# A change to a kernel

A Trainium2 kernel in raw Bass. Each change is traced through the code before it is run; then its result is given, and at the end why.

## The inputs

From the reference program:

~~~python
kernel_name = 'mk_audio_tower_d1_tok_audfeat512_r4_c4c472'
~~~

The reference program's inputs, by name, type and shape:

~~~text
x: float32 [32, 125, 23]
L0_tok_W: float32 [128, 115]
L0_tok_b: float32 [128]
L0_tok_gamma: float32 [128]
L0_tok_beta: float32 [128]
L0_attn_edge_index: int32 [2, 8192]
L0_attn_edge_attr: float32 [8192, 3]
L0_attn_q_w: float32 [128, 128]
L0_attn_q_b: float32 [128]
L0_attn_k_w: float32 [128, 128]
L0_attn_k_b: float32 [128]
L0_attn_v_w: float32 [128, 128]
L0_attn_v_b: float32 [128]
L0_attn_o_w: float32 [128, 128]
L0_attn_o_b: float32 [128]
L0_attn_eb_w: float32 [8, 3]
L0_attn_eb_b: float32 [8]
L0_ffn_Wr: float32 [128, 8]
L0_ffn_br: float32 [8]
L0_ffn_W1: float32 [8, 128, 512]
L0_ffn_b1: float32 [8, 512]
L0_ffn_W2: float32 [8, 512, 128]
L0_ffn_b2: float32 [8, 128]
~~~

## The kernel

This version passes the check below. Parts that the changes do not touch are left out, as marked.

~~~python
from contextlib import ExitStack
import numpy as np
import concourse.bass as bass
from concourse import mybir
F32 = mybir.dt.float32
BF16 = mybir.dt.bfloat16
I32 = mybir.dt.int32
ALU = mybir.AluOpType
ACT = mybir.ActivationFunctionType
AX = mybir.AxisListType
EPS = 1e-5
B, TF, DI = 32, 125, 23
CTX = 5
L = TF - CTX + 1
N = B * L
D = 128
H, HD = 8, 16
HB = 32
HG = 4
SEG = (L - 1) // 4
RUN = (SEG + CTX) * DI
CH = 4 * L
NCH = N // CH
PL = 2 * L
NP = B // 2
NEDGE = 8192
EF = NEDGE // 128
EG = 8
E, F = 8, 512
FC = F // 128
NT = (N + E * 127) // 128
RING = 8
NOROW = 8192
CAP = 4352
XT = NT - -(-N // 128)
WX = E + D + 1
ROW = 2 * D + 2
GROUPS = tuple((b, 4) for b in range(0, B // 2, 4)) + tuple((b, 2) for b in range(B // 2, B, 2))
NG = len(GROUPS)
def build(nc, x, tok_W, tok_b, gamma, beta, edge_index, edge_attr, q_w, q_b, k_w, k_b, v_w, v_b, o_w, o_b,
          eb_w, eb_b, Wr, br, W1, b1, W2, b2, out):
    with ExitStack() as ctx:
        def sb(name, shape, dt=F32):
            return ctx.enter_context(nc.sbuf_tensor(name, shape, dt))
        def sem(name):
            return ctx.enter_context(nc.semaphore(name))
        region_d = nc.dram_tensor("region_d", [E * CAP + XT * 128, ROW], F32, kind="Internal").ap()
        psS = ctx.enter_context(nc.psum_tensor("psS", [128, 4, 512], F32))
        psO = ctx.enter_context(nc.psum_tensor("psO", [128, 512], F32))
        psU = ctx.enter_context(nc.psum_tensor("psU", [128, 512], F32))
        psB = ctx.enter_context(nc.psum_tensor("psB", [128, 2, 512], F32))
        banks = [psS[:, 0, :], psS[:, 1, :], psS[:, 2, :], psS[:, 3, :], psO[:, :], psU[:, :],
                 psB[:, 0, :], psB[:, 1, :]]
        ident = sb("ident", [128, 128])
        before = sb("before", [128, 128], BF16)
        ones_bf = sb("ones_bf", [128, 128], BF16)
        slot_iota = sb("slot_iota", [128, 128], BF16)
        rank8 = sb("rank8", [128, E])
        tile_starts = sb("tile_starts", [1, B - 1])
        tile_iota = sb("tile_iota", [1, NT])
        tile_rows = sb("tile_rows", [1, NT])
        idX = sb("idX", [128, WX])
        owX = sb("owX", [128, WX])
        base_row = sb("base_row", [1, 4, E], BF16)
        ones_e = sb("ones_e", [1, E])
        pads = sb("pads", [128, ROW])
        col_iota = sb("col_iota", [128, EF * EG])
        minus_half = sb("minus_half", [128, 2])
        tokW_sb = sb("tokW_sb", [128, CTX * DI])
        tokWT = sb("tokWT", [128, 128])
        proj_in = sb("proj_in", [128, 4, D])
        qwT = sb("qwT", [128, H * HB])
        kwT = sb("kwT", [128, H * HB])
        vwT = sb("vwT", [128, D])
# ... lines 75 to 79 left out
        col3 = sb("col3", [128, 5])
        ob_bc = sb("ob_bc", [128, WX])
        br_bc = sb("br_bc", [128, E])
        ebw_bc = sb("ebw_bc", [128, 3 * H])
        ebb_bc = sb("ebb_bc", [128, H])
# ... lines 85 to 114 left out
        h0T = sb("h0T", [128, PL])
        h0k = sb("h0k", [128, 2, WX])
        sq1 = sb("sq1", [128, 2, D])
        sq2 = sb("sq2", [128, 2, D])
# ... lines 119 to 126 left out
        V = sb("V", [128, 2, 2, H, HB])
        nmax = sb("nmax", [128, 128])
        PT = sb("PT", [128, 2, HG, 2, L])
        OTs = sb("OTs", [128, 2, L])
        rden = sb("rden", [128, H])
        on = sb("on", [128, D])
        oT = sb("oT", [128, L])
        ss2 = sb("ss2", [128, 4])
        var2 = sb("var2", [128, 4])
        rs2 = sb("rs2", [128, 4])
        rows = sb("rows", [128, B, E + ROW])
        lg = sb("lg", [128, 8, E])
# ... lines 139 to 142 left out
        seen = sb("seen", [128, NG + 1, E], BF16)
# ... lines 144 to 150 left out
        dlim = sb("dlim", [1, 2, E])
# ... lines 152 to 176 left out
        s_S, s_half, s_nT, s_ST, s_PV, s_bT, s_OT, s_P = map(sem, "s_S s_half s_nT s_ST s_PV s_bT s_OT s_P".split())
        s_h0, s_xn_T, s_k, s_q, s_V = map(sem, "s_h0 s_xn_T s_k s_q s_V".split())
        s_max, s_rd, s_on, s_qm, s_h1, s_sq2, s_x2 = map(sem, "s_max s_rd s_on s_qm s_h1 s_sq2 s_x2".split())
        s_kT, s_Vs, s_lg, s_sq1 = map(sem, "s_kT s_Vs s_lg s_sq1".split())
        s_exp, s_OTs, s_oT, s_h0T, s_h0k, s_xT, s_qs = map(sem, "s_exp s_OTs s_oT s_h0T s_h0k s_xT s_qs".split())
        s_v1, s_r1, s_xn, s_h0b, s_v2, s_r2 = map(sem, "s_v1 s_r1 s_xn s_h0b s_v2 s_r2".split())
        s_top = sem("s_top")
        r_oh, r_sum, r_seen, r_rank, r_pick, r_pos, r_cnt, r_chain, r_eid, r_row, r_again, r_mask, f_si = map(
            sem, "r_oh r_sum r_seen r_rank r_pick r_pos r_cnt r_chain r_eid r_row r_again r_mask f_si".split())
# ... lines 186 to 192 left out
        N_CONST = 20
        N_COLS, N_ROWS = 5, 4
        STEPS = B + 6
        def ranked(g):
            b0, nb = GROUPS[g]
            return b0 + nb + 4
        def scatter_step(b):
            g = next(n for n, (b0, nb) in enumerate(GROUPS) if b0 <= b < b0 + nb)
            return ranked(g) + 1 + b - GROUPS[g][0]
        def has(t, back, n=B):
            return 0 <= t - back < n
        psJ = psS[:, :, :].rearrange("p b (h n) -> p (b h) n", n=256)
        def score_set(t):
            return psJ[0:L, t % 2 * HG:t % 2 * HG + HG, :].rearrange("p j (a n) -> p j a n", a=2)[:, :, :, 0:L]
        block = ctx.enter_context(nc.Block())
        @block.sync
        def _(sp):
# ... lines 210 to 217 left out
            for n, v in enumerate((q_b, k_b)):
                sp.dma_start(qk_row[0:1, n, :].rearrange("p (h c) -> p h c", c=HB)[:, :, 0:HD],
                             v.rearrange("(a h c) -> a h c", a=1, c=HD)).then_inc(l_qkb, 16)
            for t, v in ((br_bc, br), (ebb_bc, eb_b)):
                sp.dma_start(t[:, :], v.partition_broadcast(128)).then_inc(l_rows, 16)
# ... lines 223 to 230 left out
            sp.dma_start(region_d[0:E * CAP, :].rearrange("(e r) c -> r e c", r=CAP)[0:128, :, :],
                         pads[:, :].unsqueeze(1).to_broadcast([128, E, ROW])).then_inc(d_pads, 16)
            sp.dma_start(region_d[E * CAP:E * CAP + XT * 128, :].rearrange("(n r) c -> r n c", r=128),
                         pads[:, :].unsqueeze(1).to_broadcast([128, XT, ROW])).then_inc(d_pads, 16)
            sp.wait_ge(d_rows, 16 * B)
            sp.wait_ge(d_pads, 32)
# ... lines 237 to 244 left out
        def _(pool):
            pool.memset(qk_row[:, :, :], 0.0).then_inc(s_rowset, 1)
            pool.wait_ge(s_rowset, 1)
            pool.memset(qk_row[:, 0, :].rearrange("p (h c) -> p h c", c=HB)[:, :, HD:HD + 1], 4.0).then_inc(s_rowset, 1)
            for g in range(2):
                pool.memset(qk_row[:, 1, g * 128:(g + 1) * 128].rearrange("p (h c) -> p h c", c=HB)[:, :, HD + 1 + g:HD + 2 + g],
                            1.0).then_inc(s_rowset, 1)
            pool.memset(ident[:, :], 0.0).then_inc(s_const, 1)
            pool.memset(before[:, :], 1.0).then_inc(s_const, 1)
            pool.memset(ones_bf[:, :], 1.0).then_inc(s_const, 1)
            pool.memset(ones_e[:, :], 1.0).then_inc(s_const, 1)
            pool.memset(minus_half[:, :], -0.5).then_inc(s_const, 1)
            pool.memset(qwT[:, :], 0.0).then_inc(s_const, 1)
            pool.memset(kwT[:, :], 0.0).then_inc(s_const, 1)
            pool.memset(bias_pad[:, :], 0.0).then_inc(s_const, 1)
            pool.memset(V[:, :, :, :, HD + 1:HB], 0.0).then_inc(s_const, 1)
            pool.memset(V[:, :, :, :, HD:HD + 1], 1.0).then_inc(s_const, 1)
            pool.memset(idX[:, E + D:WX], 1.0 / D).then_inc(s_const, 1)
            pool.memset(nmax[:, :], 0.0).then_inc(s_const, 1)
            fl = dict(allow_small_or_imprecise_dtypes=True)
# ... lines 265 to 282 left out
            pool.iota(part0[:, :], pattern=[[0, 1]], base=0, channel_multiplier=1, **fl).then_inc(s_colio, 1)
            pool.memset(seen[:, 0, :], 0.0).then_inc(s_colio, 1)
            pool.iota(base_e[:, :], pattern=[[CAP, E]], base=0, channel_multiplier=0, **fl).then_inc(s_colio, 1)
            pool.memset(lim[:, E:E + 1], float(E * CAP + XT * 128)).then_inc(s_colio, 1)
# ... lines 287 to 290 left out
            pool.wait_ge(a_var, 1)
            pool.tensor_scalar(bn_r[:, 0:1], bn_mv[:, 1:2], 1.0, EPS, ALU.mult, ALU.add).then_inc(a_pool, 1)
            pool.wait_ge(a_pool, 1)
            pool.tensor_tensor(bn_r[:, 1:2], bn_r[:, 0:1], minus_half[:, 0:1], ALU.pow).then_inc(a_rstd, 1)
# ... lines 295 to 297 left out
            def norm1_first(p):
                pool.wait_ge(s_sq1, 2 * p + 2)
                pool.tensor_scalar(var1[0:L, :], ss1[0:L, :], 1.0 / D, EPS, ALU.mult, ALU.add).then_inc(s_v1, 1)
                if p > 0:
                    pool.wait_ge(s_xn, 2 * p)
                pool.wait_ge(s_v1, p + 1)
                pool.tensor_tensor(rs1[0:L, :], var1[0:L, :], minus_half[0:L, :], ALU.pow).then_inc(s_r1, 1)
                if p > 0:
                    pool.wait_ge(s_xn_T, p)
                pool.wait_ge(s_r1, p + 1)
                pool.tensor_scalar(xn[0:L, 0, :], h0k[0:L, 0, E:E + D], rs1[0:L, 0:1], 0.0, ALU.mult, ALU.add).then_inc(s_xn, 1)
            def norm1_second(p):
                pool.tensor_scalar(xn[0:L, 1, :], h0k[0:L, 1, E:E + D], rs1[0:L, 1:2], 0.0, ALU.mult, ALU.add).then_inc(s_xn, 1)
                pool.wait_ge(a_ob, 1)
                pool.tensor_tensor(rows[0:L, 2 * p:2 * p + 2, 0:WX], h0k[0:L, :, :],
                                   ob_bc[0:L, :].unsqueeze(1).to_broadcast([L, 2, WX]), ALU.add).then_inc(s_h0b, 1)
            def rstd2(b):
                c = slice(b % 4, b % 4 + 1)
                pool.wait_ge(s_sq2, b + 1)
                pool.tensor_scalar(var2[0:L, c], ss2[0:L, c], 1.0 / D, EPS, ALU.mult, ALU.add).then_inc(s_v2, 1)
                pool.wait_ge(s_v2, b + 1)
                if b >= 4:
                    pool.wait_ge(s_x2, b - 3)
                    pool.wait_ge(s_lg, b - 3)
                pool.tensor_tensor(rs2[0:L, c], var2[0:L, c], minus_half[0:L, 0:1], ALU.pow).then_inc(s_r2, 1)
            def scatter_rows(b):
                g = next(n for n, (b0, nb) in enumerate(GROUPS) if b0 <= b < b0 + nb)
                pool.wait_ge(r_pos, g + 1)
                pool.wait_ge(s_x2, b + 1)
                pool.indirect_dma_start(region_d, bass.IndirectOffsetOnAxis(pos[0:L, b:b + 1], 0), rows[0:L, b, E:E + ROW], None,
                                        bounds_check=E * CAP - 1, oob_is_err=False).then_inc(d_rows, 16)
# ... lines 329 to 357 left out
        def _(act):
# ... lines 359 to 375 left out
            def batch_norm(p):
                if p > 0:
                    act.wait_ge(s_h0, p)
                act.activation(h0T[:, :], yT[:, p * PL:(p + 1) * PL], ACT.Identity, bias=bn_ac[:, 1:2],
                               scale=bn_ac[:, 0:1]).then_inc(s_h0T, 1)
            def h0_copy(p, bank):
                act.wait_ge(s_h0, p + 1)
                if p > 0:
                    act.wait_ge(s_h0b, p)
                act.activation(h0k[0:L, :, :], bank[0:L, 0:2 * WX].rearrange("p (k d) -> p k d", k=2),
                               ACT.Identity).then_inc(s_h0k, 1)
            def xT_copy(p, bank):
                act.wait_ge(s_xn_T, p + 1)
                if p >= 2:
                    act.wait_ge(s_V, p - 1)
                act.activation(xT[:, p % 2, :], bank[:, 0:PL], ACT.Identity).then_inc(s_xT, 1)
            def q_copy(p, bank):
                act.wait_ge(s_q, p + 1)
                for g in range(2):
                    act.activation(qT[:, p % 2, g, :], bank[:, g * PL:(g + 1) * PL], ACT.Identity,
                                   bias=qk_col[:, g:g + 1], scale=0.25).then_inc(s_qs, 1)
            def v_copy(p, bank):
                act.wait_ge(s_V, p + 1)
                if p >= 2:
                    act.wait_ge(s_PV, 2 * p - 2)
                act.activation(V[0:L, p % 2, :, :, 0:HD], bank[0:L, 0:2 * D].rearrange("p (k h c) -> p k h c", k=2, c=HD),
                               ACT.Identity).then_inc(s_Vs, 1)
# ... lines 403 to 414 left out
            for t in range(STEPS):
# ... lines 416 to 424 left out
                if has(t, 4):
                    b = t - 4
                    act.wait_ge(s_r2, b + 1)
                    act.activation(rows[0:L, b, WX:WX + D], rows[0:L, b, E:E + D], ACT.Identity,
                                   scale=rs2[0:L, b % 4:b % 4 + 1]).then_inc(s_x2, 1)
                if has(t, 1):
                    act.wait_ge(s_ST, t)
# ... lines 432 to 434 left out
                if has(t, 2):
                    act.wait_ge(s_OT, t - 1)
                    act.activation(oT[:, :], psO[:, 256:256 + L], ACT.Identity).then_inc(s_oT, 1)
                if even and p < NP:
                    v_copy(p, psB[:, 1, :])
# ... lines 440 to 443 left out
            def W1_copy(s):
                e = act.value_load(eid[0:1, s:s + 1], min_val=0, max_val=E - 1)
                if s >= 2:
                    act.wait_ge(f_L1, s - 1)
                act.activation(W1_tile[:, s % 2, :], W1_sb[:, bass.ds(e * F, F)], ACT.Identity).then_inc(f_w1, 1)
                return e
            def xgT_copy(s):
                act.wait_ge(f_Xt, s + 1)
                if s >= 2:
                    act.wait_ge(f_L1, s - 1)
                act.activation(xgT[:, s % 2, :], psB[:, s % 2, 0:128], ACT.Identity).then_inc(f_xT, 1)
            act.wait_ge(f_b1, 1)
            act.activation(b1T[:, :], psS[:, 2, 0:E * FC], ACT.Identity).then_inc(f_b1T, 1)
# ... lines 457 to 474 left out
        def _(dve):
            links = [0]
            def link(ins, chain=a_chain, count=links):
                count[0] += 1
                ins.then_inc(chain, 1)
                dve.wait_ge(chain, count[0])
# ... lines 481 to 487 left out
            dve.scalar_tensor_tensor(out=key[:, :], in0=edge_f[:, 1, :], scalar=1.0, in1=edge_v[:, :],
                                     op0=ALU.add, op1=ALU.mult).then_inc(a_keyed, 1)
            dve.wait_ge(s_power, 2)
            link(dve.tensor_copy(power[:, 1, :].bitcast(I32), power[:, 0, :]))
# ... lines 492 to 497 left out
            def target_onehots(c):
                dve.tensor_tensor(target1h[:, 8 * c:8 * c + 8, :],
                                  slot_iota[:, 1:L + 1].unsqueeze(1).to_broadcast([128, 8, L]),
                                  keyT[:, 8 * c:8 * c + 8].unsqueeze(2).to_broadcast([128, 8, L]),
                                  ALU.is_equal).then_inc(a_1h, 1)
# ... lines 503 to 505 left out
            for n, w in enumerate((qwT, kwT)):
                dve.tensor_copy(w[:, :].rearrange("p (h c) -> p h c", c=HB)[:, :, 0:HD],
                                banks[1][:, n * D:(n + 1) * D].rearrange("p (h c) -> p h c", c=HD)).then_inc(a_wts, 1)
            dve.tensor_copy(vwT[:, :], banks[1][:, 2 * D:3 * D]).then_inc(a_wts, 1)
            target_onehots(2)
            dve.wait_ge(a_bias, 1)
            dve.wait_ge(a_wrc, 1)
            dve.tensor_scalar(qk_col[:, 0:2], banks[2][:, 0:2], 0.25, None, ALU.mult).then_inc(a_wts, 1)
            dve.tensor_copy(qk_col[:, 2:4], banks[2][:, 2:4]).then_inc(a_wts, 1)
            dve.tensor_copy(idX[:, 0:E], banks[2][:, 8:8 + E]).then_inc(a_wts, 1)
# ... lines 516 to 524 left out
            dve.wait_ge(l_cols, 16 * N_COLS)
            dve.tensor_copy(vb_mat[:, :], col3[:, 3:4].to_broadcast([128, D])).then_inc(a_vbm, 1)
            dve.tensor_copy(ob_mat[:, :], col3[:, 4:5].to_broadcast([128, D])).then_inc(a_vbm, 1)
            dve.wait_ge(a_owp, 1)
            dve.tensor_copy(owX[:, :], banks[4][:, 0:WX]).then_inc(a_owx, 1)
            dve.wait_ge(a_rstd, 1)
            dve.wait_ge(l_cols, 16 * N_COLS)
            link(dve.tensor_tensor(bn_ac[:, 0:1], bn_r[:, 1:2], col3[:, 1:2], ALU.mult))
            link(dve.tensor_tensor(bn_r[:, 0:1], bn_mv[:, 0:1], bn_ac[:, 0:1], ALU.mult))
            dve.tensor_tensor(bn_ac[:, 1:2], col3[:, 2:3], bn_r[:, 0:1], ALU.subtract).then_inc(a_ac, 1)
            bits = banks[3][0:L, 0:EF * EG]
            dve.wait_ge(a_bits, 1)
            dve.wait_ge(s_colio, 1)
            link(dve.scalar_tensor_tensor(out=col_hit[0:L, :], in0=bits, scalar=0.0, in1=col_iota[0:L, :],
                                          op0=ALU.is_gt, op1=ALU.mult))
            link(dve.tensor_reduce(found[0:L, 0:1], col_hit[0:L, :], AX.X, ALU.max))
            link(dve.scalar_tensor_tensor(out=picked[0:L, :], in0=col_iota[0:L, :], scalar=found[0:L, 0:1], in1=bits,
                                          op0=ALU.is_equal, op1=ALU.mult, accum_out=found[0:L, 1:2]))
            link(dve.tensor_scalar(found[0:L, 2:3].bitcast(I32), found[0:L, 1:2].bitcast(I32), 23, None,
                                   ALU.arith_shift_right))
            link(dve.tensor_copy(last[0:L, 0:1], found[0:L, 2:3].bitcast(I32)))
            link(dve.scalar_tensor_tensor(out=last[0:L, 0:1], in0=found[0:L, 0:1], scalar=float(128 // EG),
                                          in1=last[0:L, 0:1], op0=ALU.mult, op1=ALU.add))
            link(dve.tensor_scalar(last[0:L, 1:2], found[0:L, 0:1], 0.0, None, ALU.is_gt))
            dve.tensor_scalar(last_i[0:L, :], last[0:L, 0:1], -127.0 - 128 // EG, 0.0, ALU.add, ALU.max).then_inc(a_lasti, 1)
            def squares1(p):
                dve.wait_ge(s_h0k, p + 1)
                if p > 0:
                    dve.wait_ge(s_v1, p)
                    dve.wait_ge(s_sq1, 2 * p)
                for k in range(2):
                    dve.scalar_tensor_tensor(out=sq1[0:L, k, :], in0=h0k[0:L, k, E:E + D], scalar=1.0, in1=h0k[0:L, k, E:E + D],
                                             op0=ALU.mult, op1=ALU.mult, accum_out=ss1[0:L, k:k + 1]).then_inc(s_sq1, 1)
            dve.wait_ge(a_vbo, 1)
            dve.tensor_copy(ob_bc[0:L, :], banks[5][0:L, 256:256 + WX]).then_inc(a_ob, 1)
            squares1(0)
            squares1(1)
            dve.wait_ge(l_attr, 16)
            dve.wait_ge(l_rows, 16 * N_ROWS)
            for n in range(3):
                link(dve.scalar_tensor_tensor(
                    out=ebias[0:L, :], in0=ebw_bc[0:L, :].rearrange("p (h k) -> p h k", k=3)[:, :, n],
                    scalar=attr[0:L, n:n + 1], in1=(ebb_bc if n == 0 else ebias)[0:L, :], op0=ALU.mult, op1=ALU.add))
            dve.tensor_scalar(bias_pad[0:L, :].rearrange("p (h c) -> p h c", c=HB)[:, :, HD], ebias[0:L, :],
                              last[0:L, 1:2], None, ALU.mult).then_inc(a_bpad, 1)
            dve.wait_ge(a_biasT, 1)
            for g in range(2):
                ins = dve.tensor_scalar(addK[:, g, :], banks[5][:, g * 128:g * 128 + L], qk_col[:, 2 + g:3 + g], None, ALU.add)
            ins.then_inc(a_addk, 1)
            dve.wait_ge(a_addk, 1)
            def k_copy(p):
                dve.wait_ge(s_k, p + 1)
                if p >= 2:
                    dve.wait_ge(s_ST, 2 * p - 2)
                dve.tensor_tensor(kT[:, p % 2, :, :].rearrange("p g (k m) -> p g k m", m=L),
                                  psB[:, 0, 0:2 * PL].rearrange("p (g k m) -> p g k m", g=2, m=L),
                                  addK[:, :, :].unsqueeze(2).to_broadcast([128, 2, 2, L]), ALU.add).then_inc(s_kT, 1)
            def expert_max(g):
                b0, nb = GROUPS[g]
                v = b0 % 8
                dve.wait_ge(s_lg, b0 + nb)
                dve.tensor_reduce(top[0:L, 0, 0:nb], lg[0:L, v:v + nb, :], AX.X, ALU.max).then_inc(s_top, 1)
                dve.wait_ge(s_top, 4 * g + 1)
                dve.tensor_tensor(eq[0:L, 0, 0:nb, :], lg[0:L, v:v + nb, :],
                                  top[0:L, 0, 0:nb].unsqueeze(2).to_broadcast([L, nb, E]), ALU.is_equal).then_inc(s_top, 1)
            def expert_rank(g):
                b0, nb = GROUPS[g]
                dve.wait_ge(s_top, 4 * g + 2)
                dve.tensor_tensor(eq[0:L, 1, 0:nb, :], eq[0:L, 0, 0:nb, :],
                                  rank8[0:L, :].unsqueeze(1).to_broadcast([L, nb, E]), ALU.mult).then_inc(s_top, 1)
                dve.wait_ge(s_top, 4 * g + 3)
                dve.tensor_reduce(top[0:L, 1, 0:nb], eq[0:L, 1, 0:nb, :], AX.X, ALU.max).then_inc(s_top, 1)
            def expert_onehot(g):
                b0, nb = GROUPS[g]
                dve.wait_ge(s_top, 4 * g + 4)
                dve.tensor_tensor(oh_bf[0:L, b0:b0 + nb, :], rank8[0:L, :].unsqueeze(1).to_broadcast([L, nb, E]),
                                  top[0:L, 1, 0:nb].unsqueeze(2).to_broadcast([L, nb, E]), ALU.is_equal).then_inc(r_oh, 1)
            def expert_seen(g):
                b0, nb = GROUPS[g]
                dve.wait_ge(r_oh, g + 1)
                with nc.allow_low_precision("whole numbers up to 32"):
                    dve.tensor_reduce(oh_sum[0:L, :], oh_bf[0:L, b0:b0 + nb, :].rearrange("p b e -> p e b"), AX.X,
                                      ALU.add).then_inc(r_sum, 1)
                dve.wait_ge(r_sum, g + 1)
                dve.tensor_tensor(seen[0:L, g + 1, :], seen[0:L, g, :], oh_sum[0:L, :], ALU.add).then_inc(r_seen, 1)
            def row_places(g):
                b0, nb = GROUPS[g]
                dve.wait_ge(r_rank, g + 1)
                dve.tensor_tensor(picked_row[0:L, 0:nb, :], psU[0:L, 416:416 + nb * E].rearrange("p (b e) -> p b e", e=E),
                                  oh_bf[0:L, b0:b0 + nb, :], ALU.mult).then_inc(r_pick, 1)
                dve.wait_ge(r_pick, g + 1)
                with nc.allow_low_precision("whole numbers"):
                    dve.tensor_reduce(pos[0:L, b0:b0 + nb], picked_row[0:L, 0:nb, :], AX.X, ALU.add).then_inc(r_pos, 1)
            k_copy(0)
            squares1(2)
            for t in range(STEPS):
                p, even = t // 2, t % 2 == 0
                if has(t, 3):
                    b = t - 3
                    dve.wait_ge(s_P, b + 1)
                    dve.wait_ge(s_h0b, b // 2 + 1)
                    dve.tensor_tensor(rows[0:L, b, 0:WX], psU[0:L, 128:128 + WX], rows[0:L, b, 0:WX], ALU.add).then_inc(s_h1, 1)
                for g in range(NG):
                    if ranked(g) + 1 == t:
                        row_places(g)
                if has(t, 4):
                    b = t - 4
                    dve.wait_ge(s_r2, b + 1)
                    dve.scalar_tensor_tensor(out=lg[0:L, b % 8, :], in0=rows[0:L, b, 0:E], scalar=rs2[0:L, b % 4:b % 4 + 1],
                                             in1=br_bc[0:L, :], op0=ALU.mult, op1=ALU.add).then_inc(s_lg, 1)
                for g in range(NG):
                    if ranked(g) == t:
                        expert_onehot(g)
                if has(t, 2):
                    dve.wait_ge(s_bT, t - 1)
                    o17 = psU[0:L, 272:272 + H * (HD + 1)].rearrange("p (h c) -> p h c", h=H)
                    dve.reciprocal(rden[0:L, :], o17[:, :, HD]).then_inc(s_rd, 1)
                    dve.wait_ge(s_rd, t - 1)
                    dve.tensor_tensor(on[0:L, :].rearrange("p (h c) -> p h c", c=HD), o17[:, :, 0:HD],
                                      rden[0:L, :].unsqueeze(2).to_broadcast([L, H, HD]), ALU.mult).then_inc(s_on, 1)
                if has(t, 0):
                    dve.wait_ge(s_S, t + 1)
                    dve.tensor_reduce(nmax[0:L, :].rearrange("p (j c) -> p j c", c=HB)[:, :, HD + 1:HD + 3], score_set(t),
                                      AX.X, ALU.max, negate=True).then_inc(s_max, 1)
                if has(t, 3):
                    b = t - 3
                    dve.wait_ge(s_h1, b + 1)
                    if b >= 2:
                        dve.wait_ge(s_sq2, b - 1)
                    if b >= 4:
                        dve.wait_ge(s_v2, b - 3)
                    dve.scalar_tensor_tensor(out=sq2[0:L, b % 2, :], in0=rows[0:L, b, E:E + D], scalar=1.0, in1=rows[0:L, b, E:E + D],
                                             op0=ALU.mult, op1=ALU.mult, accum_out=ss2[0:L, b % 4:b % 4 + 1]).then_inc(s_sq2, 1)
                if has(t, 0):
                    if t > 0:
                        dve.wait_ge(s_ST, t)
                    dve.wait_ge(s_nT, t + 1)
                    dve.tensor_tensor(qm[:, :, :], qT[:, p % 2, :, t % 2 * L:t % 2 * L + L],
                                      psU[:, 0:L].unsqueeze(1).to_broadcast([128, 2, L]), ALU.add).then_inc(s_qm, 1)
                if even and p + 1 < NP:
                    k_copy(p + 1)
                if not even and p + 3 < NP:
                    squares1(p + 3)
                for g in range(NG):
                    if ranked(g) - 1 == t:
                        expert_max(g)
                        expert_rank(g)
                    if ranked(g) == t:
                        expert_seen(g)
            rl = [0]
            def rlink(ins):
                link(ins, r_chain, rl)
            dve.wait_ge(r_cnt, 1)
            ne, tiles, skip = (cnt[0:1, n, :] for n in range(3))
            dve.tensor_copy(ne, psU[0:1, 0:E]).then_inc(r_chain, 1)
            rl[0] += 1
            dve.tensor_scalar(dlim[0:1, 0, :], psU[0:1, 0:E], -128.0, 0.0, ALU.add, ALU.max).then_inc(r_chain, 1)
            rl[0] += 1
            dve.wait_ge(r_chain, 1)
            dve.tensor_tensor(cmpt[0:1, :, :], ne.unsqueeze(2).to_broadcast([1, E, B - 1]),
                              tile_starts[0:1, :].unsqueeze(1).to_broadcast([1, E, B - 1]), ALU.is_gt).then_inc(r_chain, 1)
            rl[0] += 1
            dve.wait_ge(r_chain, 2)
            rlink(dve.tensor_tensor(lim[0:1, 0:E], dlim[0:1, 0, :], base_e[0:1, :], ALU.add))
            dve.tensor_reduce(tiles, cmpt[0:1, :, :], AX.X, ALU.add).then_inc(r_chain, 1)
            rl[0] += 1
            rlink(dve.tensor_tensor(dlim[0:1, 1, :], lim[0:1, 1:E + 1], lim[0:1, 0:E], ALU.subtract))
            dve.tensor_scalar(skip, tiles, -128.0, float(CAP), ALU.mult, ALU.add).then_inc(r_chain, 1)
            rl[0] += 1
            rlink(dve.tensor_tensor_scan(tscan[0:1, :], ones_e[0:1, :], tiles, 0.0, ALU.mult, ALU.add))
            rlink(dve.tensor_tensor(past[0:1, 0, :, :], tscan[0:1, :].unsqueeze(1).to_broadcast([1, NT, E]),
                                    tile_iota[0:1, :].unsqueeze(2).to_broadcast([1, NT, E]), ALU.is_le))
            dve.tensor_reduce(tab[0:1, 0, :], past[0:1, 0, :, :], AX.X, ALU.add).then_inc(r_chain, 1)
            rl[0] += 1
            dve.tensor_tensor(past[0:1, 1, :, :], past[0:1, 0, :, :], skip.unsqueeze(1).to_broadcast([1, NT, E]),
                              ALU.mult).then_inc(r_chain, 1)
            rl[0] += 1
            dve.wait_ge(r_chain, rl[0] - 1)
            dve.tensor_scalar(eid[0:1, :], tab[0:1, 0, :], float(E - 1), None, ALU.min).then_inc(r_eid, 1)
            dve.tensor_tensor(past[0:1, 2, :, :], past[0:1, 0, :, :], dlim[0:1, 1, :].unsqueeze(1).to_broadcast([1, NT, E]),
                              ALU.mult).then_inc(r_chain, 1)
            rl[0] += 1
            dve.wait_ge(r_chain, rl[0])
            rlink(dve.tensor_reduce(tab[0:1, 1:3, :], past[0:1, 1:3, :, :], AX.X, ALU.add))
            rlink(dve.tensor_tensor(tab[0:1, 3, :], tab[0:1, 1, :], tile_rows[0:1, :], ALU.add))
            dve.scalar_tensor_tensor(out=row0[0:1, :], in0=tab[0:1, 2, :], scalar=lim[0:1, 0:1], in1=tab[0:1, 3, :],
                                     op0=ALU.add, op1=ALU.min).then_inc(r_row, 1)
            dve.wait_ge(r_row, 1)
            dve.tensor_tensor(again[0:1, :], tab[0:1, 3, :], row0[0:1, :], ALU.subtract).then_inc(r_again, 1)
            dve.wait_ge(r_mask, 1)
            rlink(dve.tensor_scalar(mask[:, :], psO[:, 0:NT], part0[:, 0:1], float(NOROW), ALU.is_gt, ALU.mult))
            dve.wait_ge(l_ffn, 48)
            dve.wait_ge(f_b1T, 1)
            dve.wait_ge(r_eid, 1)
            def finish_rows(s):
                u = s % RING
                if s >= RING:
                    dve.wait_ge(f_sca[u], 16 * (s // RING))
                dve.wait_ge(f_L2, s + 1)
                dve.wait_ge(f_rs, s + 1)
                dve.tensor_tensor(y_out[:, u, :], (psO if s % 2 == 0 else psU)[:, 0:D], resid[:, u, :], ALU.add).then_inc(f_y, 1)
            for s in range(NT):
                u = s % RING
# ... lines 728 to 731 left out
                for c in range(FC // 2, FC):
                    ins = dve.tensor_scalar(hT[:, s % 2, c * 128:(c + 1) * 128], psS[:, 2 + s % 2, c % 2 * 128:(c % 2 + 1) * 128],
                                            b1T[:, bass.ds(e * FC + c, 1)], 0.0, ALU.add, ALU.max)
                ins.then_inc(f_hV, 1)
                dve.wait_ge(f_ld[u], 16 * (s // RING + 1))
# ... lines 737 to 743 left out
        def _(pe):
# ... lines 745 to 748 left out
            for t in range(8):
# ... lines 750 to 758 left out
                if t == 6:
                    pe.wait_ge(l_qkb, 32)
                    for n in range(4):
                        ins = pe.matmul(banks[2][:, n:n + 1], qk_row[0:1, n // 2, n % 2 * 128:n % 2 * 128 + 128],
                                        ident[0:1, 0:1], start=True, stop=True)
                    ins.then_inc(a_bias, 1)
                    pe.wait_ge(a_cen, 1)
                    pe.wait_ge(l_wr, 16)
                    pe.matmul(banks[2][:, 8:8 + E], idX[:, E:E + D], Wr_sb[:, :], start=True, stop=True).then_inc(a_wrc, 1)
                if t >= 5:
                    pe.wait_ge(a_wts, (1, 4, 7)[t - 5])
# ... lines 770 to 775 left out
            for c in range(NCH):
                pe.matmul(banks[(3 + c) % 8][:, 0:CH], tokWT[0:CTX * DI, :], patT[0:CTX * DI, c * CH:(c + 1) * CH],
                          start=True, stop=True).then_inc(a_y, 1)
            pe.wait_ge(a_relu, 1)
            pe.wait_ge(s_power, 3)
# ... lines 781 to 785 left out
            def transpose_h0(p, bank):
                pe.wait_ge(s_h0T, p + 1)
                for k in range(2):
                    ins = pe.matmul(bank[0:L, k * WX:(k + 1) * WX], h0T[:, k * L:(k + 1) * L], idX[:, :], start=True, stop=True)
                ins.then_inc(s_h0, 1)
            def transpose_xn(p, bank):
                pe.wait_ge(s_xn, 2 * p + 2)
                for k in range(2):
                    ins = pe.transpose(bank[:, k * L:(k + 1) * L], xn[0:L, k, :], ident[0:L, 0:L])
                ins.then_inc(s_xn_T, 1)
            def project(p, g, bank, w):
                pe.wait_ge(s_xT, p + 1)
                return pe.matmul(bank[:, g * PL:(g + 1) * PL], w[:, g * 128:(g + 1) * 128], xT[:, p % 2, :],
                                 start=True, stop=True)
            def values(p, bank):
                pe.wait_ge(s_xT, p + 1)
                for k in range(2):
                    ins = pe.matmul(bank[0:L, k * D:(k + 1) * D], xT[:, p % 2, k * L:(k + 1) * L], vwT[:, :],
                                    start=True, stop=True)
                ins.then_inc(s_V, 1)
            def scores(t, part):
                for a in range(2):
                    for i in range(2):
                        if has(t, 0):
                            j, n0 = 2 * i + part, t % 2 * L
                            rws = slice(j * HB, (j + 1) * HB)
                            ins = pe.matmul(psJ[0:L, t % 2 * HG + j, a * 128:a * 128 + L], qT[rws, t // 2 % 2, a, n0:n0 + L],
                                            kT[rws, t // 2 % 2, a, n0:n0 + L], start=True, stop=True)
                            if part == 1 and a == 1 and i == 1:
                                ins.then_inc(s_S, 1)
                        if has(t, 1):
                            j, u, n0 = 2 * i + 1 - part, t - 1, (t - 1) % 2 * L
                            rws = slice(j * HB, (j + 1) * HB)
                            ins = pe.matmul(psJ[0:L, u % 2 * HG + j, a * 128:a * 128 + L], kT[rws, u // 2 % 2, a, n0:n0 + L],
                                            qm[rws, a, :], start=True, stop=True)
                            if part == 1 and a == 1 and i == 1:
                                ins.then_inc(s_ST, 1)
                if part == 0:
                    ins.then_inc(s_half, 1)
            pe.wait_ge(a_relu, NCH)
            pe.wait_ge(a_wts, 7)
            pe.matmul(banks[4][:, 0:WX], proj_in[:, 3, :], idX[:, :], start=True, stop=True).then_inc(a_owp, 1)
            pe.wait_ge(a_vbm, 2)
            pe.wait_ge(a_owx, 1)
            pe.matmul(banks[5][0:L, 256:256 + WX], vb_mat[:, 0:L], owX[:, :], start=True, stop=False)
            pe.matmul(banks[5][0:L, 256:256 + WX], ob_mat[:, 0:L], idX[:, :], start=False, stop=True).then_inc(a_vbo, 1)
            transpose_h0(0, banks[6])
            transpose_h0(1, banks[7])
# ... lines 834 to 843 left out
            ins.then_inc(s_k, 1)
            for g in range(2):
                ins = project(0, g, banks[7], qwT)
            ins.then_inc(s_q, 1)
            transpose_xn(1, banks[3])
            def rank_rows(g):
                b0, nb = GROUPS[g]
                pe.wait_ge(r_oh, g + 1)
                if g > 0:
                    pe.wait_ge(r_seen, g)
                to = psU[0:L, 416:416 + nb * E]
                pe.matmul(to, before[0:L, 0:L], oh_bf[0:L, b0:b0 + nb, :].rearrange("p b e -> p (b e)"), start=True, stop=False)
                pe.matmul(to, ones_bf[0:1, 0:L], base_row[0:1, 0:nb, :].rearrange("p b e -> p (b e)"), start=False, stop=False)
                for j in range(nb - 1):
                    pe.matmul(psU[0:L, 416 + (j + 1) * E:416 + nb * E], ones_bf[0:L, 0:L],
                              oh_bf[0:L, b0 + j, :].unsqueeze(1).to_broadcast([L, nb - 1 - j, E]), start=False, stop=False)
                pe.matmul(to, ones_bf[0:L, 0:L], seen[0:L, g, :].unsqueeze(1).to_broadcast([L, nb, E]),
                          start=False, stop=True).then_inc(r_rank, 1)
            pe.wait_ge(s_colio, 6)
            pe.wait_ge(a_addk, 1)
            pe.wait_ge(a_ob, 1)
            pe.wait_ge(s_xT, 2)
            pe.wait_ge(s_h0k, 3)
            for t in range(STEPS):
                p, even = t // 2, t % 2 == 0
                if has(t, 0):
                    if t >= 2:
                        pe.wait_ge(s_exp, t - 1)
                    if even:
                        pe.wait_ge(s_kT, p + 1)
                        pe.wait_ge(s_qs, 2 * p + 2)
                if has(t, 1):
                    pe.wait_ge(s_qm, t)
                if t <= B:
                    scores(t, 0)
                if has(t, 3):
                    pe.wait_ge(s_h1, t - 2)
                for g in range(NG):
                    if ranked(g) + 1 == t:
                        pe.wait_ge(r_pick, g + 1)
                if has(t, 2):
                    pe.wait_ge(s_OTs, t - 1)
                    for a in range(2):
                        ins = pe.matmul(psU[0:L, 272 + a * HG * (HD + 1):272 + (a + 1) * HG * (HD + 1)], OTs[:, a, :],
                                        ident[:, :].rearrange("p (j c) -> p j c", c=HB)[:, :, 0:HD + 1], start=True, stop=True)
                    ins.then_inc(s_bT, 1)
                if t <= B:
                    pe.wait_ge(s_half, t + 1)
                    scores(t, 1)
                if even and p + 1 < NP:
                    if p > 0:
                        pe.wait_ge(s_qs, 2 * p + 2)
                    for g in range(2):
                        ins = project(p + 1, g, psB[:, 0, :], kwT)
                    ins.then_inc(s_k, 1)
                if not even and p + 1 < NP:
                    pe.wait_ge(s_kT, p + 2)
                    for g in range(2):
                        ins = project(p + 1, g, psB[:, 0, :], qwT)
                    ins.then_inc(s_q, 1)
                if has(t, 2):
                    pe.wait_ge(s_on, t - 1)
                    pe.transpose(psO[:, 256:256 + L], on[0:L, :], ident[0:L, 0:L]).then_inc(s_OT, 1)
                for g in range(NG):
                    if ranked(g) == t:
                        rank_rows(g)
                if even and p < NP:
                    if p > 0 and p + 1 < NP:
                        pe.wait_ge(s_xT, p + 2)
                    values(p, psB[:, 1, :])
                if not even and p + 2 < NP:
                    pe.wait_ge(s_Vs, p + 1)
                    pe.wait_ge(s_h0k, min(p + 4, NP))
                    transpose_xn(p + 2, psB[:, 1, :])
                if has(t, 0):
                    pe.wait_ge(s_max, t + 1)
                    pe.transpose(psU[:, 0:L], nmax[0:L, :], ident[0:L, 0:L]).then_inc(s_nT, 1)
                if has(t, 1):
                    pe.wait_ge(s_exp, t)
                    pe.wait_ge(s_Vs, (t - 1) // 2 + 1)
                    if has(t, 2):
                        pe.wait_ge(s_oT, t - 1)
                    for a in range(2):
                        for j in range(HG):
                            ins = pe.matmul(psO[j * HB:(j + 1) * HB, a * 128:a * 128 + L], V[0:L, (t - 1) // 2 % 2, (t - 1) % 2, a * HG + j, :],
                                            PT[0:L, (t - 1) % 2, j, a, :], start=True, stop=True)
                    ins.then_inc(s_PV, 1)
                if even and p + 3 < NP:
                    pe.wait_ge(s_Vs, p + 1)
                    transpose_h0(p + 3, psB[:, 1, :])
                if has(t, 2):
                    pe.wait_ge(s_oT, t - 1)
                    if has(t, 0):
                        pe.wait_ge(s_qm, t + 1)
                    pe.matmul(psU[0:L, 128:128 + WX], oT[:, :], owX[:, :], start=True, stop=True).then_inc(s_P, 1)
            pe.wait_ge(r_seen, NG)
            pe.wait_ge(s_h1, B)
            pe.matmul(psU[0:1, 0:E], ones_bf[0:L, 0:1], seen[0:L, NG, :], start=True, stop=True).then_inc(r_cnt, 1)
            pe.wait_ge(l_ffn, 48)
            pe.wait_ge(s_exp, B)
            pe.transpose(psS[:, 2, 0:E * FC], b1_in[:, :], ident[0:E * FC, 0:E * FC]).then_inc(f_b1, 1)
            def transpose_rows(s):
                pe.wait_ge(f_ld[s % RING], 16 * (s // RING + 1))
                if s >= 2:
                    pe.wait_ge(f_xT, s - 1)
                pe.transpose(psB[:, s % 2, 0:128], xg[:, s % RING, D + 1:2 * D + 1], ident[:, :]).then_inc(f_Xt, 1)
            pe.wait_ge(r_eid, 1)
            pe.wait_ge(r_pos, NG)
            pe.wait_ge(r_chain, 2)
            pe.wait_ge(r_again, 1)
            pe.matmul(psO[:, 0:NT], ones_bf[0:1, :], again[0:1, :], start=True, stop=True).then_inc(r_mask, 1)
            pe.wait_ge(f_b1T, 1)
            transpose_rows(0)
            for s in range(NT + 1):
                if s < NT:
                    if s + 1 < NT:
                        transpose_rows(s + 1)
                    pe.wait_ge(f_xT, s + 1)
                    pe.wait_ge(f_w1, s + 1)
                    if s >= 2:
                        pe.wait_ge(f_hA, s - 1)
                        pe.wait_ge(f_hV, s - 1)
                    for c in range(FC):
                        ins = pe.matmul(psS[:, c // 2 * 2 + s % 2, c % 2 * 128:(c % 2 + 1) * 128],
                                        W1_tile[:, s % 2, c * 128:(c + 1) * 128], xgT[:, s % 2, :],
                                        start=True, stop=True)
                    ins.then_inc(f_L1, 1)
                if s > 0:
                    e = pe.value_load(eid[0:1, s - 1:s], min_val=0, max_val=E - 1)
                    pe.wait_ge(f_hA, s)
                    pe.wait_ge(f_hV, s)
                    if s >= 3:
                        pe.wait_ge(f_y, s - 2)
                    for c in range(FC):
                        ins = pe.matmul((psU if s % 2 == 0 else psO)[:, 0:D], hT[:, (s + 1) % 2, c * 128:(c + 1) * 128],
                                        W2_sb[:, bass.ds(e * F + c * D, D)], start=(c == 0), stop=(c == FC - 1))
                    ins.then_inc(f_L2, 1)
_INS = ['x', 'L0_tok_W', 'L0_tok_b', 'L0_tok_gamma', 'L0_tok_beta', 'L0_attn_edge_index', 'L0_attn_edge_attr',
# ... lines 982 to 984 left out
def kernel(**inputs):
# ... lines 986 to 989 left out
    for name in _INS:
        a = np.ascontiguousarray(inputs[name])
        arrays[f"in_{name}"] = a
        args.append(nc.dram_tensor(f"in_{name}", a.shape, mybir.dt.from_np(a.dtype), kind="ExternalInput").ap())
    out = nc.dram_tensor("out_0", (N, D), F32, kind="ExternalOutput").ap()
# ... lines 995 to 998 left out
~~~

## The check

Each version is built for the chip and then run in the instruction-level simulator with its race detector on. The run must end, and the outputs must be finite and agree with the reference within bounds. A version can fail by a data race, a semaphore race, a deadlock, NaN or inf, wrong values, a read of memory that it has not written, or a refusal by the build. The simulator fills memory that was never written with NaN and refuses most reads of bytes that still belong to an earlier tile.

## Change 1, to the kernel above

~~~diff
--- before.py
+++ after.py
@@ -35,7 +35,7 @@
 XT = NT - -(-N // 128)
 WX = E + D + 1
 ROW = 2 * D + 2
-GROUPS = tuple((b, 4) for b in range(0, B // 2, 4)) + tuple((b, 2) for b in range(B // 2, B, 2))
+GROUPS = tuple((b, 4) for b in range(0, B - 8, 4)) + tuple((b, 2) for b in range(B - 8, B, 2))
 NG = len(GROUPS)
 def build(nc, x, tok_W, tok_b, gamma, beta, edge_index, edge_attr, q_w, q_b, k_w, k_b, v_w, v_b, o_w, o_b,
           eb_w, eb_b, Wr, br, W1, b1, W2, b2, out):
@@ -619,6 +619,30 @@
             squares1(2)
             for t in range(STEPS):
                 p, even = t // 2, t % 2 == 0
+                if not even and p + 1 < NP:
+                    k_copy(p + 1)
+                if even and p >= 1 and p + 2 < NP:
+                    squares1(p + 2)
+                if has(t, 4):
+                    b = t - 4
+                    dve.wait_ge(s_r2, b + 1)
+                    dve.scalar_tensor_tensor(out=lg[0:L, b % 8, :], in0=rows[0:L, b, 0:E], scalar=rs2[0:L, b % 4:b % 4 + 1],
+                                             in1=br_bc[0:L, :], op0=ALU.mult, op1=ALU.add).then_inc(s_lg, 1)
+                for g in range(NG):
+                    if ranked(g) - 1 == t:
+                        expert_max(g)
+                    if ranked(g) == t:
+                        expert_rank(g)
+                        expert_onehot(g)
+                    if ranked(g) + 1 == t:
+                        expert_seen(g)
+                if has(t, 2):
+                    dve.wait_ge(s_bT, t - 1)
+                    o17 = psU[0:L, 272:272 + H * (HD + 1)].rearrange("p (h c) -> p h c", h=H)
+                    dve.reciprocal(rden[0:L, :], o17[:, :, HD]).then_inc(s_rd, 1)
+                    dve.wait_ge(s_rd, t - 1)
+                    dve.tensor_tensor(on[0:L, :].rearrange("p (h c) -> p h c", c=HD), o17[:, :, 0:HD],
+                                      rden[0:L, :].unsqueeze(2).to_broadcast([L, H, HD]), ALU.mult).then_inc(s_on, 1)
                 if has(t, 3):
                     b = t - 3
                     dve.wait_ge(s_P, b + 1)
@@ -627,21 +651,6 @@
                 for g in range(NG):
                     if ranked(g) + 1 == t:
                         row_places(g)
-                if has(t, 4):
-                    b = t - 4
-                    dve.wait_ge(s_r2, b + 1)
-                    dve.scalar_tensor_tensor(out=lg[0:L, b % 8, :], in0=rows[0:L, b, 0:E], scalar=rs2[0:L, b % 4:b % 4 + 1],
-                                             in1=br_bc[0:L, :], op0=ALU.mult, op1=ALU.add).then_inc(s_lg, 1)
-                for g in range(NG):
-                    if ranked(g) == t:
-                        expert_onehot(g)
-                if has(t, 2):
-                    dve.wait_ge(s_bT, t - 1)
-                    o17 = psU[0:L, 272:272 + H * (HD + 1)].rearrange("p (h c) -> p h c", h=H)
-                    dve.reciprocal(rden[0:L, :], o17[:, :, HD]).then_inc(s_rd, 1)
-                    dve.wait_ge(s_rd, t - 1)
-                    dve.tensor_tensor(on[0:L, :].rearrange("p (h c) -> p h c", c=HD), o17[:, :, 0:HD],
-                                      rden[0:L, :].unsqueeze(2).to_broadcast([L, H, HD]), ALU.mult).then_inc(s_on, 1)
                 if has(t, 0):
                     dve.wait_ge(s_S, t + 1)
                     dve.tensor_reduce(nmax[0:L, :].rearrange("p (j c) -> p j c", c=HB)[:, :, HD + 1:HD + 3], score_set(t),
@@ -661,16 +670,6 @@
                     dve.wait_ge(s_nT, t + 1)
                     dve.tensor_tensor(qm[:, :, :], qT[:, p % 2, :, t % 2 * L:t % 2 * L + L],
                                       psU[:, 0:L].unsqueeze(1).to_broadcast([128, 2, L]), ALU.add).then_inc(s_qm, 1)
-                if even and p + 1 < NP:
-                    k_copy(p + 1)
-                if not even and p + 3 < NP:
-                    squares1(p + 3)
-                for g in range(NG):
-                    if ranked(g) - 1 == t:
-                        expert_max(g)
-                        expert_rank(g)
-                    if ranked(g) == t:
-                        expert_seen(g)
             rl = [0]
             def rlink(ins):
                 link(ins, r_chain, rl)
@@ -877,10 +876,13 @@
                 if t <= B:
                     scores(t, 0)
                 if has(t, 3):
-                    pe.wait_ge(s_h1, t - 2)
-                for g in range(NG):
-                    if ranked(g) + 1 == t:
-                        pe.wait_ge(r_pick, g + 1)
+                    if t >= 4:
+                        pe.wait_ge(s_h1, t - 3)
+                    for g in range(NG):
+                        if ranked(g) + 2 == t:
+                            pe.wait_ge(r_pick, g + 1)
+                    pe.wait_ge(s_oT, t - 2)
+                    pe.matmul(psU[0:L, 128:128 + WX], oT[:, :], owX[:, :], start=True, stop=True).then_inc(s_P, 1)
                 if has(t, 2):
                     pe.wait_ge(s_OTs, t - 1)
                     for a in range(2):
@@ -906,6 +908,10 @@
                     pe.transpose(psO[:, 256:256 + L], on[0:L, :], ident[0:L, 0:L]).then_inc(s_OT, 1)
                 for g in range(NG):
                     if ranked(g) == t:
+                        if has(t, 3):
+                            pe.wait_ge(s_h1, t - 2)
+                        if g > 0:
+                            pe.wait_ge(r_pick, g)
                         rank_rows(g)
                 if even and p < NP:
                     if p > 0 and p + 1 < NP:
@@ -931,11 +937,6 @@
                 if even and p + 3 < NP:
                     pe.wait_ge(s_Vs, p + 1)
                     transpose_h0(p + 3, psB[:, 1, :])
-                if has(t, 2):
-                    pe.wait_ge(s_oT, t - 1)
-                    if has(t, 0):
-                        pe.wait_ge(s_qm, t + 1)
-                    pe.matmul(psU[0:L, 128:128 + WX], oT[:, :], owX[:, :], start=True, stop=True).then_inc(s_P, 1)
             pe.wait_ge(r_seen, NG)
             pe.wait_ge(s_h1, B)
             pe.matmul(psU[0:1, 0:E], ones_bf[0:L, 0:1], seen[0:L, NG, :], start=True, stop=True).then_inc(r_cnt, 1)
~~~

### Trace

1. The diff, in order.
 - `GROUPS`: was 4 fours and 8 twos; now fours at b0 = 0..20 and twos at 24, 26, 28, 30. NG goes from 12 to 10, and `seen` has 11 slices.
 - DVE, added at the top of the step: `k_copy`, `squares1`, `lg`, the expert functions and the o17 normalisation (psB bank 0, h0k, lg, eq, top, oh_bf, seen, psU 272:408).
 - DVE, removed: the same work at its old places, so h1 and `row_places` now follow the o17 work.
 - PE, start of step: the `s_h1, t - 2` wait becomes `s_h1, t - 3`; the r_pick wait moves to `ranked(g) + 2 == t`; the P matmul (psU 128:265, `s_P`) moves here.
 - PE, before `rank_rows`: new waits on s_h1 and r_pick.
 - PE, end of step: the old P matmul and its `s_qm, t + 1` wait go.

2. Group arithmetic. `ranked` gives 8, 12, 16, 20, 24, 28, then 30, 32, 34, 36. STEPS is 38, so `ranked(g) + 1` = 37 is the last trip and is reached. lg slices `b0 % 8` are 0 or 4 for fours and 0, 2, 4, 6 for twos, so none passes slot 8. `rank_rows` reaches column 416 + 32 = 448 of 512, and base_row has 4 entries. All fit.

3. Are the expert counts on s_top still in order? Max(g) runs at ranked-1, rank and onehot at ranked, seen at ranked+1. Groups are at least 2 steps apart: at t=29 seen(5) and max(6) run, at t=30 rank(6). Nothing of group g+1 increments s_top before group g has added four, so `4 * g + k` holds. lg(b0+nb-1) is issued at t = b0+nb+3 = ranked-1, above `expert_max` in the same step. lg slot b is rewritten at t=b+12, past its read at b0+nb+3 at the latest. `rank_rows(g)` waits `r_seen, g`, and seen(g-1) is at ranked(g-1)+1, before ranked(g).

4. k_copy and squares1. k_copy(p+1) moves from the end of step 2p to the start of 2p+1; s_k = p+2 comes from PE in step 2p. The `s_ST` = 2p it needs also comes from PE step 2p. PE's `s_kT, p + 2` in step 2p+1 comes after only P, bT and scores, none of which needs that k_copy. squares1(q) moves from the end of step 2q-5 to the start of 2q-4: q=3 at t=2, q=15 at t=26, and 0, 1, 2 precede the loop. None is lost.

5. psU holds nT (0:121), P (128:265), o17 (272:408) and ranks (416:448) in one bank. The Trainium skill's PSUM page says two engines on one bank and quadrant collide even at different addresses, so every PE write must be ordered against every DVE read. P at step t, b=t-3: earlier readers are qm(t-1), h1(t-4), row_places at t-1 and on(t-1). `pe.wait_ge(s_qm, t)` stands ahead of scores(t,0); at t=33 and 34 no newer qm exists. `s_h1, t - 3` covers h1(t-4). A row_places at t-1 has ranked+2 == t, which is the moved r_pick wait. PE passed `s_on, t - 2` in step t-1. Each reader is named.

6. bT at step t follows P with only s_OTs between. Can h1(t-3) read while bT writes, now that the old s_h1 wait has gone? DVE first executes `dve.wait_ge(s_bT, t - 1)` for o17, and h1 stands after it, so the read starts after bT finishes. At t=34 there is no bT. row_places is later still.

7. nT at step t waits `s_max, t + 1`. DVE issues the max after on, h1 and row_places; row_places itself waits r_pick. For h1 the order rests on DVE being a strict FIFO: the max, whose `s_max` increment PE waits for, is issued behind it. The later rewrite of h1's own bytes has the explicit s_h1 wait in step 5.

8. rank_rows at t=8: `s_on, 7` was passed before the OT transpose, and `s_h1, 6` covers b=5. At t=30: `s_h1, 28`, `r_pick, 6`. At t=34: no o17, `s_h1, 32`, `r_pick, 8`. At t=36: h1 is finished, `r_pick, 9`. Does the new s_h1 wait close a cycle? Of PE step t, DVE h1 in step t needs s_P (earlier in that step) and s_bT (also earlier), neither behind the wait. No cycle there.

9. The o17 and oT buffers. oT is rewritten by ACT after `act.wait_ge(s_OT, t - 1)`; PE issues P(t) before that transpose, and matmuls complete in program order, so P has read oT. P needs `s_oT, t - 2`, given by ACT in step t-1; at t=34 that is 32, from ACT step 33. `on` is rewritten by DVE in step t, formerly after s_P. Is the previous transpose's read of it still finished? `s_bT, t - 1` is raised by bT(t), issued behind transpose OT(t-1), so yes. psO 256: is rewritten after P's s_oT wait.

10. The tail. `psU[0:1, 0:E]` is written after `r_seen, NG` and `s_h1, B`. seen(9) precedes row_places(9) in step 37, so nothing explicit orders that count matmul after row_places(9), which reads 416:432. Bytes are disjoint, the bank is shared. Formerly seen(11) ended step 36 and row_places(11) opened step 37, with no DVE work between, so this adjacency is unchanged by the diff: it is a residual risk, not a new one. FFN writes to psU come after `r_pos, NG`.

11. Pool. At scatter_step = ranked+1, `scatter_rows` waits `r_pos, g + 1`. DVE formerly did row_places before lg in that step; now lg's `s_r2, b + 1` (b=t-4) comes first. Could Pool sit in the scatter while DVE waits for rstd2(t-4)? Only if Pool issues that rstd2 behind the scatter. Pool's step loop is left out, so it cannot be settled. rstd2(t-4) needs s_sq2 from DVE step t-1 and, from `b >= 4`, s_x2 and s_lg of earlier steps, so an order that puts it first is feasible.

12. Data of the moved lg: rows of b=t-4 were written by h1 in step t-1, and sq2 there waited s_h1 before feeding s_r2. The values are ready. Arithmetic is unchanged apart from grouping; seen still sums all earlier groups and within-group prefixes cover nb=4.

13. Weighing. No printed line yields a certain fault. The riskiest new access is bT into psU with h1 unread; DVE's `s_bT` wait ahead of h1 closes it. Remaining doubts are the unseen Pool order (a hang) and the shared bank at the tail. The forecast is a pass.

Verdict before the run: it passes the check (chance of passing: 80 in 100).

### Result

The version failed with a data race.

~~~text
PsumBankConflict: PSUM bank conflict (core 0): DVE READ(psU) and the earlier PE WRITE(psU) both use PSUM bank 5, partitions 0-31, and nothing orders them: the earlier instruction is PE instruction #1259 and engine DVE is only synchronized with PE instructions through #1258.
Prior Instruction I-7761 :  PE Matmult wait:S[s_h1]>=32 out=[dt.float32@psU_set:[[512, 1], [1, 8]]] in=[dt.bfloat16@seen_set+80:[[88, 121], [1, 8]], dt.bfloat16@ones_bf_set:[[128, 121], [1, 1]]] start_tensor_calc=True stop_tensor_calc=True tile_size=(128, 32) tile_position=(0, 0)  update:S[r_cnt]++1
Current Instruction I-4295 : DVE TensorTensor wait:S[r_rank]>=10 out=[dt.float32@picked_row_set:[[32, 121], [1, 16]]] in=[dt.float32@psU_set+416:[[512, 121], [1, 16]], dt.bfloat16@oh_bf_set+240:[[256, 121], [1, 16]]] op=AluOpType.mult  update:S[r_pick]++1
~~~

## Trying a fix

Step 10 names this pair: PE #1259, the count matmul (`s_h1` >= 32), against `row_places(9)` (`r_rank` >= 10). Its "unchanged" is wrong: the old wait ran at `ranked(g) + 1`, step 37; the moved one needs 38, past STEPS and `has(t, 3)`. The count needs `r_pick` >= NG.

~~~diff
--- before.py
+++ after.py
@@ -939,4 +939,5 @@
                     transpose_h0(p + 3, psB[:, 1, :])
             pe.wait_ge(r_seen, NG)
+            pe.wait_ge(r_pick, NG)
             pe.wait_ge(s_h1, B)
             pe.matmul(psU[0:1, 0:E], ones_bf[0:L, 0:1], seen[0:L, NG, :], start=True, stop=True).then_inc(r_cnt, 1)
~~~

The count matmul now starts after the tenth `r_pick` increment, which the reported DVE read of psU gives. That read needs only `r_rank` >= 10, from PE step 36, so no cycle arises. Group 8 is covered by the `r_pick` wait before `rank_rows(9)`, and groups 0 to 7 by the waits ahead of P. No space or count changes. What remains is a fault in the later phase that the stop hid, which the printed waits make unlikely. Chance of passing: 91 in 100.

The patched version passed the check.

The run confirms that the added wait closes the fault and that it does not deadlock; the patched version was not run on a chip. The wait cures the fault: it orders the count matmul after the last `row_places` product, and the reduction into `pos` may still overlap. It gives up the overlap of the count matmul with that product and keeps the whole change. The printed code shows no other place to mend.

## Why change 1 failed

Two engines' accesses to one PSUM bank and quadrant need an order, whatever their columns. Before the change the pick wait stood at loop level, outside any `has`, and fired for the last group, so PE could not leave the loop before that read. A run on a chip could go wrong too: the Trainium skill's PSUM page states that such an overlap raises `PSUM_COLLISION` and mostly returns wrong reads (not run).

The trace in hindsight. Step 10 met the exact pair and dismissed it: "this adjacency is unchanged by the diff: it is a residual risk, not a new one". It compared only the DVE order and did not ask which PE wait had covered `row_places` before. The removed lines `if ranked(g) + 1 == t:` and `pe.wait_ge(r_pick, g + 1)` were printed, at loop level.

Step 1 already missed this, recording the move without the new guard `has(t, 3)`. What step 10 said of the DVE order was true; only the PE wait was lost. The step even set down "Bytes are disjoint, the bank is shared", the condition that step 5 had taken as needing an order. Step 13 was then false in saying that no printed line yields a certain fault: the moved wait and its new guard were printed. The doubt of step 11, a hang over the Pool order, did not come about: the patched version ran to its end.

To carry over. When a wait in a pipelined loop is moved to a later step or under a new guard, run its condition for the last group and check that every access after the loop that conflicts with that group's read is still ordered behind it; in PSUM, ask this per bank and quadrant, not per column.
